# A change to a kernel

A Trainium2 kernel in raw Bass. Each change is traced through the code before it is run; then its result is given, and at the end why.

## The inputs

From the reference program:

~~~python
kernel_name = 'mk_adaln_ffn_d1_seqx_r4_26e5df'
_drawn_inputs = setup_inputs
def setup_inputs(seed: int=0):
    np.random.seed(seed)
    _w = jnp.asarray
    def _rec_inputs():
        import jax
        import jax.numpy as jnp
        _rk = jax.random.key(seed)
        x = -7.109e-05 + 0.9999 * jax.random.normal(jax.random.fold_in(_rk, 1), (128, 64, 1024), jnp.float32)
        _lenS = 64 - jax.random.randint(jax.random.fold_in(_rk, 7), (128,), 0, max(1, 64 // 4) + 1, jnp.int32)
        _lenS2 = 64 - jax.random.randint(jax.random.fold_in(_rk, 8), (128,), 0, max(1, 64 // 4) + 1, jnp.int32)
        itok_B_0_15 = jax.random.randint(jax.random.fold_in(_rk, 11), (128,), 0, 16, jnp.int32)
        return (x, itok_B_0_15)
    x, itok_B_0_15 = _rec_inputs()
    def _L0_cond_setup():
        import jax, jax.numpy as jnp
        import numpy as np
        B, C, T = (64, 64, 1024)
        S, D = (16, 64)
        key = jax.random.key(seed)
        k1, k2, k3 = jax.random.split(key, 3)
        x = jax.random.normal(k1, (B, C, T), dtype=jnp.float32)
        condition = jax.random.randint(k2, (B,), 0, S, dtype=jnp.int64)
        bound = float(np.sqrt(6.0 / C))
        weights = jax.random.uniform(k3, (S, C, D), dtype=jnp.float32, minval=-bound, maxval=bound)
        return {'x': x, 'condition': condition, 'weights': weights}
    _L0_cond_all = _L0_cond_setup()
    _L0_cond_in = {k: v for k, v in _L0_cond_all.items() if k in ('weights',)}
    del _L0_cond_all
    def _L0_ffn_setup():
        import jax, jax.numpy as jnp
        import numpy as np
        BATCH, TOK, DIM, OUT = (4, 512, 1024, 1024)
        E, R, TOP_K = (8, 16, 2)
        SCALING = 16.0 / R
        key = jax.random.key(seed)
        ks = jax.random.split(key, 6)
        return {'x': jax.random.normal(ks[0], (BATCH, TOK, DIM), dtype=jnp.float32), 'W_base': jax.random.normal(ks[1], (OUT, DIM), dtype=jnp.float32) / np.sqrt(DIM), 'b_base': jax.random.normal(ks[2], (OUT,), dtype=jnp.float32) * 0.01, 'W_gate': jax.random.normal(ks[3], (E, DIM), dtype=jnp.float32) * 0.01, 'A': jax.random.normal(ks[4], (E, R, DIM), dtype=jnp.float32) / np.sqrt(DIM), 'B': jax.random.normal(ks[5], (OUT, OUT // OUT * R * 0 + R), dtype=jnp.float32)[None].repeat(E, 0) * 0.0 + jax.random.normal(ks[5], (E, OUT, R), dtype=jnp.float32) * 0.02}
    _L0_ffn_all = _L0_ffn_setup()
    _L0_ffn_in = {k: v for k, v in _L0_ffn_all.items() if k in ('W_base', 'b_base', 'W_gate', 'A', 'B')}
    del _L0_ffn_all
    return {'x': x, 'itok_B_0_15': itok_B_0_15, 'L0_cond_weights': _L0_cond_in['weights'], 'L0_ffn_W_base': _L0_ffn_in['W_base'], 'L0_ffn_b_base': _L0_ffn_in['b_base'], 'L0_ffn_W_gate': _L0_ffn_in['W_gate'], 'L0_ffn_A': _L0_ffn_in['A'], 'L0_ffn_B': _L0_ffn_in['B']}
def setup_inputs(seed=0):
    import zlib
    import numpy as np
    out = dict(_drawn_inputs(seed))
    spreads = {}
    factors = {'L0_ffn_b_base': 8.0}
    for name, (base, spread) in spreads.items():
        noise = np.random.default_rng([zlib.crc32(name.encode()), seed]).standard_normal(out[name].shape)
        drawn = base * np.exp(spread * noise) if base else spread * noise
        out[name] = jnp.asarray(drawn.astype(out[name].dtype))
    for name, factor in factors.items():
        out[name] = (out[name] * factor).astype(out[name].dtype)
    return out
~~~

## The kernel

This version passes the check below. Parts that the changes do not touch are left out, as marked.

~~~python
from contextlib import ExitStack
import concourse.bass as bass
from concourse import mybir
F32 = mybir.dt.float32
F32R = mybir.dt.float32r
I32 = mybir.dt.int32
U32 = mybir.dt.uint32
BF16 = mybir.dt.bfloat16
ALU = mybir.AluOpType
ACT = mybir.ActivationFunctionType
P = 128
BANK = 512
BASE_COLS = [312, 448, 264]
L, Q, R = 0, 1, 2
B11, B21, B22, NT4, T1, T2, T3 = range(7)
A11, A12, A21, A22 = range(4)
TURN = 32
BLOCKS = (P // TURN) ** 2
WARM_UP = 10
def adaln_ffn(nc, x, x_t, cond, cond_w, w_t, b_t, b_base, out):
    ROWS, T = x.shape
    C, S, D = cond_w.shape
    ER, O = b_t.shape
    COLS = w_t.shape[1]
    HG = COLS - O
# ... lines 26 to 28 left out
    KT = T // P
    KH = KT // 2
    PAIRS = TILES // 2
    width = [n + HG * (c == L) for c, n in enumerate(BASE_COLS)]
    at = [sum(width[:c]) for c in range(3)]
# ... lines 34 to 36 left out
    NS = width[Q]
    assert C == D == P // 2 and ER == P and E == 8 and sum(BASE_COLS) == O and width[L] == NS <= BANK
    with ExitStack() as ctx:
        def sb(name, shape, dt=F32):
            return ctx.enter_context(nc.sbuf_tensor(name, shape, dt))
        def shared(name, other, shape):
            with nc.sbuf_tensor(name, shape, F32) as whole:
                pass
            return whole, sb(other, shape, F32R)
        def psum(name):
            return ctx.enter_context(nc.psum_tensor(name, [P, BANK], F32))
        def sem(name):
            return ctx.enter_context(nc.semaphore(name))
# ... lines 50 to 53 left out
        w_sum, w_lo = shared("w_sum", "w_lo", [P, 7, KH, NS])
# ... lines 55 to 58 left out
        bias = sb("bias", [P, COLS])
        ident = sb("ident", [P, P])
        expert = sb("expert", [P, E])
        raw = [sb(f"raw{j}", [P, KH, P]) for j in range(4)]
        a_hi = [sb(f"a_hi{j}", [P, KH, P], F32R) for j in range(4)]
        a_lo = [sb(f"a_lo{j}", [P, KH, P], F32R) for j in range(4)]
# ... lines 65 to 69 left out
        z_sum, z_lo = zip(*[shared(f"z_sum{t}", f"z_lo{t}", [P, COLS]) for t in range(2)])
        h_sb = sb("h_sb", [P, ER])
        top = sb("top", [P, 8])
        top_at = sb("top_at", [P, 8], U32)
        one = sb("one", [P, 2])
        zeros = sb("zeros", [P, BANK], BF16)
        e = sb("e", [P, 1])
        den = sb("den", [P, 1])
        e_inv = sb("e_inv", [P, 1])
# ... lines 79 to 85 stand in the diff
        ps_r = psum("ps_r")
        ps_out = [psum(f"ps_out{c}") for c in range(3)]
        ps_hwt = psum("ps_hwt")
        ps_expert, ps_eq1, ps_route = (ps_hwt[:, P + j * E:P + (j + 1) * E] for j in range(3))
        S2_AT, S3_AT, S1_AT = 0, 1, 2
        s2_hi, s2_lo, s2 = s_hi[S2_AT], s_lo[S2_AT], s_sum[S2_AT]
        s3_hi, s3_lo, s3 = s_hi[S3_AT], s_lo[S3_AT], s_sum[S3_AT]
        s1_hi, s1_lo, s1 = s_hi[S1_AT], s_lo[S1_AT], s_sum[S1_AT]
# ... lines 94 to 96 left out
        s_bias_in = sem("bias_in")
        s_r_in = [sem(f"r_in{j}") for j in range(4)]
        s_w_in = {g: [sem(f"w{g}_in{h}") for h in range(2)] for g in ("B11", "B21", "B12", "B22")}
# ... lines 100 to 111 left out
        s_w0_hi = {g: sem(f"{g}_hi_made") for g in ("B11", "B21", "B12", "B22")}
        s_w0_lo = {g: sem(f"{g}_lo_made") for g in ("B11", "B21", "B12", "B22")}
        s_t_sum = {t: sem(f"T{t}_summed") for t in (1, 2, 3, 4)}
        s_t_hi = {t: sem(f"T{t}_hi_made") for t in (1, 2, 3, 4)}
        s_t_lo = {t: sem(f"T{t}_lo_made") for t in (1, 2, 3, 4)}
        s_raw_in = [sem(f"raw{j}_in") for j in range(4)]
        s_a_hi = [sem(f"a{j}_hi_ready") for j in range(4)]
        s_a_lo = [sem(f"a{j}_lo_ready") for j in range(4)]
        s_s_sum = {j: sem(f"S{j}_summed") for j in (1, 2, 3, 4)}
        s_s_hi = {j: sem(f"S{j}_hi_ready") for j in (1, 2, 3, 4)}
        s_s_lo = {j: sem(f"S{j}_lo_ready") for j in (1, 2, 3, 4)}
        s_p = {j: sem(f"P{j}_summed") for j in (1, 2, 3, 4, 5, 6, 7)}
# ... lines 124 to 129 stand in the diff
        s_z_hi = [[sem(f"z{t}{c}_hi_ready") for c in range(3)] for t in range(2)]
        s_z_lo = [[sem(f"z{t}{c}_lo_ready") for c in range(3)] for t in range(2)]
        s_x_in = [sem(f"x_in{t}") for t in range(2)]
        s_seed = [sem(f"out{c}_seeded") for c in range(3)]
        s_bias_clear = sem("bias_clear")
# ... lines 135 to 137 left out
        s_mixed = [[sem(f"mixed{t}{c}") for c in range(3)] for t in range(2)]
# ... lines 139 to 147 left out
        s_hw = sem("hw_ready")
        s_hwt = sem("hwt_in_psum")
        s_turned = sem("hwt_blocks_turned")
        s_hwt_hi = sem("hwt_hi_ready")
        s_hwt_lo = sem("hwt_lo_ready")
# ... lines 153 to 158 stand in the diff
            return slice(base_at[c], base_at[c] + BASE_COLS[c])
        def ks(h):
            return slice(2 * h, 2 * h + 2)
        def as_f32(tile):
            return tile.bitcast(F32)
        def pairs(engine, first, step):
            first()
# ... lines 166 to 170 left out
        def _(sp):
            w_src = w_t.rearrange("(k p) n -> p k n", p=P)
            home = {"B11": (T1, 0, L), "B21": (NT4, 1, L), "B12": (T3, 0, Q), "B22": (T2, 1, Q)}
            def load_w(g):
                at_g, half, c = home[g]
                for h in range(2):
                    sp.dma_start(w_sum[:, at_g, ks(h), :],
                                 w_src[:, half * KH + 2 * h:half * KH + 2 * h + 2, cols(c)]).then_inc(s_w_in[g][h], 16)
            def load_r(j):
                sp.dma_start(r_raw[:, ks(j), :], w_src[:, ks(j), cols(R)]).then_inc(s_r_in[j], 16)
            def load_raw(p, j):
# ... lines 182 to 184 left out
                sp.dma_start(raw[j][:], src[:, half * KH:(half + 1) * KH, :]).then_inc(s_raw_in[j], 16)
            def load_x(p, t):
                sp.dma_start(o_sb[t][:], x[bass.ds((2 * p + t) * P, P), :]).then_inc(s_x_in[t], 16)
            def store(p, t):
                sp.wait_ge(s_out[t][(Q, R)[t]], p + 1)
                sp.dma_start(out[bass.ds((2 * p + t) * P, P), :], o_sb[t][:]).then_inc(s_stored[t], 16)
            load_raw(0, A11)
            load_r(0)
            load_raw(0, A21)
            load_r(1)
            load_w("B11")
            load_raw(0, A12)
            load_raw(0, A22)
            load_r(2)
            load_r(3)
            load_w("B21")
# ... lines 201 to 213 stand in the diff
            load_raw(1, A12)
            load_x(0, 1)
# ... lines 216 to 224 stand in the diff
                    sp.wait_ge(s_a_lo[A21], p + 1)
                    load_raw(p + 1, A21)
                    sp.wait_ge(s_a_lo[A22], p + 1)
# ... lines 228 to 238 stand in the diff
                load_x(p, 1)
            pairs(sp, lambda: step(1, False, True), step)
            for t, c in ((0, L), (0, R), (0, Q), (1, L), (1, Q), (1, R)):
                sp.wait_ge(s_out[t][c], PAIRS)
                sp.dma_start(out[(TILES - 2 + t) * P:(TILES - 1 + t) * P, base(c)], o_sb[t][:, base(c)])\
                    .then_inc(s_stored[t], 16)
            sp.wait_ge(s_stored[0], 16 * (PAIRS + 2))
            sp.wait_ge(s_stored[1], 16 * (PAIRS + 2))
        @block.gpsimd
        def _(pool):
            for t in range(2):
                pool.memset(as_f32(mix[t][:]), 0.0).then_inc(s_mix_clear, 1)
            pool.memset(ident[:], 0.0).then_inc(s_mix_clear, 1)
            pool.iota(expert[:], [[1, E]], base=0, channel_multiplier=0,
                      allow_small_or_imprecise_dtypes=True).then_inc(s_iota, 1)
            pool.wait_ge(s_mix_clear, 3)
            pool.affine_select(out=ident[:], in_=ident[:], compare_op=ALU.not_equal, fill=1.0, base=0,
                               pattern=[[-1, P]], channel_multiplier=1).then_inc(s_ident, 1)
            def a_rest(p, j):
# ... lines 258 to 264 stand in the diff
                pool.wait_ge(s_raw_in[A22], 16 * p + 16)
                if not early:
# ... lines 267 to 273 stand in the diff
                                   ALU.subtract).then_inc(s_s_sum[2], 1)
            def sum_s3(p, early=False):
                pool.wait_ge(s_raw_in[A11], 16 * p + 16)
                pool.wait_ge(s_raw_in[A21], 16 * p + 16)
                if not early:
# ... lines 279 to 285 stand in the diff
                for b in range(2):
                    c = pool.value_load(cond_sb[0:1, bass.ds(p * 4 + t * 2 + b, 1)], min_val=0, max_val=S - 1)
                    part = slice(b * C, (b + 1) * C)
                    if b == 1:
                        pool.wait_ge(s_mix_half[t], p + 1)
                    pool.tensor_copy(mix[t][part, :, b * D:(b + 1) * D],
                                     table[part, bass.ds(c, 1), :, :].rearrange("p a h d -> p (a h) d"))\
# ... lines 293 to 300 left out
            def prepare(p):
                a_rest(p, A11)
                a_rest(p, A12)
                sum_s3(p)
                sum_s1(p)
                s_rest(p, 3, s3[:], s3_hi, s3_lo)
                sum_s2(p)
# ... lines 308 to 330 stand in the diff
                a_rest(p, A22)
                pool.wait_ge(s_mixed[0][Q], p)
                fetch_mix(p, 0)
                s_rest(p, 4, raw[A12][:], s2_hi, s2_lo)
                pool.wait_ge(s_mixed[1][R], p)
                fetch_mix(p, 1)
                if not last:
                    prepare(p + 1)
            pairs(pool, first, step)
        @block.scalar
        def _(act):
            act.dma_start(cond_sb[:], cond).then_inc(s_cond_in, 16)
            act.wait_ge(s_one, 1)
            act.activation(e[:], one[:, 0:1], ACT.Exp).then_inc(s_warm, 1)
            def a_top(p, j):
# ... lines 346 to 352 stand in the diff
                act.copy(r_hi[:, ks(j), :], r_raw[:, ks(j), :]).then_inc(s_r_hi, 1)
            def w_top(g, to, at_g, h):
# ... lines 355 to 367 stand in the diff
                act.copy(ps_out[c][:, 0:width[c]], bias[:, cols(c)]).then_inc(s_seed[c], 1)
            def exps(i):
                act.wait_ge(s_top, i + 1)
# ... lines 371 to 377 stand in the diff
            a_top(0, A11)
            r_top(0)
            a_top(0, A21)
            r_top(1)
            for h in range(2):
                w_top("B11", B11, T1, h)
            a_top(0, A12)
            a_top(0, A22)
# ... lines 386 to 389 left out
            act.wait_ge(s_r_sum[0], 1)
            z_top(0, R, ps_r[:, 0:width[R]])
            act.wait_ge(s_r_sum[1], 1)
            z_top(1, R, ps_5[:, 0:width[R]])
            act.wait_ge(s_table_in, 32)
            act.copy(table[:, :, 0, :], table_raw[:]).then_inc(s_table_hi, 1)
# ... lines 396 to 405 left out
            act.wait_ge(s_bias_in, 48)
            seed(0, 0, L, True)
            seed(0, 0, R, True)
            seed(0, 0, Q, True)
            act.wait_ge(s_b_in, 16)
            act.copy(b_hi[:], b_raw[:]).then_inc(s_b_hi, 1)
# ... lines 412 to 417 stand in the diff
            a_top(1, A12)
            act.wait_ge(s_p[5], 1)
            z_top(1, Q, ps_r[:, 0:NS])
            seed(0, 1, L)
            seed(0, 1, R)
            seed(0, 1, Q)
            act.wait_ge(s_p[7], 1)
            a_top(1, A21)
# ... lines 426 to 468 stand in the diff
                hwt_top(2 * p - 1)
                act.wait_ge(s_p[2], p + 1)
                z_top(0, L, ps_1[:, 0:NS])
                act.wait_ge(s_r_sum[0], p + 1)
                z_top(0, R, ps_r[:, 0:width[R]])
                if not last:
                    a_top(p + 1, A11)
                seed(p, 0, L)
                if not last:
                    a_top(p + 1, A12)
                seed(p, 0, R)
                seed(p, 0, Q)
                exps(2 * p)
                if last:
                    finish(p)
                    return
                sum_top(p + 1, 3, s3[:], s3_hi)
# ... lines 486 to 493 stand in the diff
                a_top(p + 1, A21)
                a_top(p + 1, A22)
                seed(p, 1, L)
                seed(p, 1, R)
                seed(p, 1, Q)
            def finish(p):
# ... lines 500 to 506 stand in the diff
                exps(2 * p + 1)
                seed(p, 1, R)
                pe_hwt_top(5)
                act.wait_ge(s_r_sum[1], p + 1)
                z_top(1, R, ps_r[:, 0:width[R]])
            pairs(act, first, step)
        @block.vector
        def _(dve):
            dve.memset(zeros[:], 0.0).then_inc(s_zeros, 1)
            dve.memset(one[:], 1.0).then_inc(s_one, 1)
            dve.memset(bias[:, H_AT:L_AT + E], 0.0).then_inc(s_bias_clear, 1)
            def r_rest(j):
                dve.wait_ge(s_r_hi, j + 1)
                dve.tensor_tensor(r_lo[:, ks(j), :], r_raw[:, ks(j), :], as_f32(r_hi[:, ks(j), :]),
                                  ALU.subtract).then_inc(s_r_lo, 1)
            def w_rest(g, hi, lo, at_g, h):
                dve.wait_ge(s_w0_hi[g], h + 1)
                dve.tensor_tensor(w_target(lo)[:, ks(h), :], w_sum[:, at_g, ks(h), :],
# ... lines 525 to 532 stand in the diff
                dve.tensor_tensor(w_lo[:, at_g], w_sum[:, at_g], as_f32(w_hi[:, at_g]),
                                  ALU.subtract).then_inc(s_t_lo[t], 1)
            def z_rest(p, t, c, whole):
# ... lines 536 to 543 stand in the diff
            u2 = z_sum[0][:, cols(Q)]
            u3 = z_sum[1][:, cols(Q)]
            def turn_hw(i, parts=range(P // TURN)):
# ... lines 547 to 557 stand in the diff
                dve.tensor_tensor(o_sb[t][:, base(c)], (bank or ps_out[c])[:, 0:BASE_COLS[c]], o_sb[t][:, base(c)],
                                  ALU.add).then_inc(s_out[t][c], 1)
            def rank_experts(p, t, bank=ps_out[L]):
                i = 2 * p + t
                h, logits = bank[:, H_AT:L_AT], bank[:, L_AT:L_AT + E]
                dve.wait_ge(s_mixed[t][L], p + 1)
                dve.tensor_copy(h_sb[:, 0:ER // 2], h[:, 0:ER // 2]).then_inc(s_h, 1)
                dve.max(top[:], logits).then_inc(s_top, 1)
                dve.wait_ge(s_top, i + 1)
                dve.tensor_copy(h_sb[:, ER // 2:], h[:, ER // 2:]).then_inc(s_h, 1)
                dve.max_index(top_at[:], top[:], logits).then_inc(s_top_at, 1)
                dve.wait_ge(s_top_at, i + 1)
                for eq, j in ((eq0[:], 0), (ps_eq1, 1)):
                    dve.tensor_tensor(eq, ps_expert, top_at[:, j:j + 1].to_broadcast([P, E]),
                                      ALU.is_equal).then_inc(s_eq, 1)
            def weigh_experts(p, t):
                i = 2 * p + t
                dve.wait_ge(s_e, i + 1)
                dve.tensor_scalar(den[:], e[:], 1.0, None, ALU.add).then_inc(s_den, 1)
                dve.wait_ge(s_eq, 2 * i + 2)
                dve.scalar_tensor_tensor(ps_route, ps_eq1, e[:], eq0[:],
                                         ALU.mult, ALU.add).then_inc(s_route, 1)
                dve.wait_ge(s_den, i + 1)
                dve.reciprocal(e_inv[:], den[:]).then_inc(s_e_inv, 1)
                dve.wait_ge(s_h, 2 * i + 2)
                dve.wait_ge(s_route, i + 1)
                dve.wait_ge(s_e_inv, i + 1)
                dve.scalar_tensor_tensor(hw[:].rearrange("p (e r) -> p e r", e=E),
                                         h_sb[:].rearrange("p (e r) -> p e r", e=E), e_inv[:],
                                         ps_route.unsqueeze(2).to_broadcast([P, E, RANK]),
                                         ALU.mult, ALU.mult).then_inc(s_hw, 1)
# ... lines 589 to 598 left out
            for h in range(2):
                w_rest("B12", T3, None, T3, h)
            dve.wait_ge(s_table_hi, 1)
            dve.tensor_tensor(table[:, :, 1, :], table_raw[:], as_f32(table[:, :, 0, :]),
                              ALU.subtract).then_inc(s_table_lo, 1)
            z_rest(0, 0, L, ps_1[:, 0:NS])
            w_rest("B22", B22, B22, T2, 0)
            z_rest(0, 1, L, ps_6[:, 0:NS])
            w_rest("B22", B22, B22, T2, 1)
# ... lines 608 to 616 stand in the diff
            z_rest(0, 1, Q, ps_r[:, 0:NS])
# ... lines 618 to 664 stand in the diff
                output(p - 1, 1, Q)
                output(p - 1, 1, R)
                dve.wait_ge(s_p[7], p + 1)
                add(ps_6, p1, u3).then_inc(s_u3, 1)
                rank_experts(p, 0)
                weigh_experts(p, 0)
# ... lines 671 to 677 stand in the diff
                added_rest(p, 1, Q)
# ... lines 679 to 697 stand in the diff
                output(p, 0, Q)
            def finish(p):
                hwt_rest(2 * p)
                added_rest(p, 0, Q)
                rank_experts(p, 1, ps_6)
                weigh_experts(p, 1)
                output(p, 0, L)
# ... lines 705 to 713 left out
        def _(pe):
# ... lines 715 to 723 left out
            def strassen(bank, hi, lo, g, opens, halfway=None):
                return product(bank, hi, lo, w_hi[:, g], w_lo[:, g], opens, True, not opens, halfway)
            def plain_r(bank, t, half, opens, closes):
                part = slice(half * KH, (half + 1) * KH)
                return product(bank, a_hi[2 * t + half], a_lo[2 * t + half], r_hi[:, part], r_lo[:, part],
                               opens, closes)
            def mix_chunk(p, t, c, bank=None):
                pe.wait_ge(s_z_lo[t][c], p + 1)
                pe.wait_ge(s_mix[t], p + 1)
                pe.wait_ge(s_seed[c], 2 * p + t + 1)
                for q, (m, z) in enumerate(((0, z_hi), (0, z_lo), (1, z_hi))):
                    mm = pe.matmul((bank or ps_out[c])[:, 0:width[c]], mix[t][:, m, :], z[t][:, cols(c)],
                                   start=False, stop=(q == 2), skip_group_check=True)
                mm.then_inc(s_mixed[t][c], 1)
            def turn_hw(i):
                pe.wait_ge(s_hw, i + 1)
                pe.transpose(ps_hwt[:, 0:P], hw[:], ident[:]).then_inc(s_hwt, 1)
            def lora(t, c, bank=None):
                for q, (h, b) in enumerate(((hwt_hi, b_hi), (hwt_hi, b_lo), (hwt_lo, b_hi))):
                    mm = pe.matmul((bank or ps_out[c])[:, 0:BASE_COLS[c]], h[:], b[:, base(c)], start=False,
                                   stop=(q == 2), skip_group_check=True)
                mm.then_inc(s_out_mm[t][c], 1)
# ... lines 746 to 748 left out
            def first_r(bank, t, piece):
                half, j = piece // 2, piece % 2
                if j == 0:
                    pe.wait_ge(s_a_lo[2 * t + half], 1)
# ... lines 753 to 760 left out
            def first_q(bank, t, half, g, halfway=None):
                u_hi, u_lo = {"B11": (w_hi[:, B11], w_lo[:, B11]), "B21": (w_hi[:, B21], w_lo[:, B21]),
                              "B12": (w_hi[:, T3], w_hi[:, T2]), "B22": (w_hi[:, B22], w_lo[:, B22])}[g]
                a = 2 * t + half
                for k in range(KH):
                    if k == KH // 2 and halfway:
                        halfway()
                    if k % 2 == 0:
                        pe.wait_ge(s_w0_lo[g], k // 2 + 1)
                    for q, (u, v) in enumerate(((a_hi, u_hi), (a_hi, u_lo), (a_lo, u_hi))):
                        mm = pe.matmul(bank[:, 0:NS], u[a][:, k, :], v[:, k, :],
                                       start=(half == 0 and k == 0 and q == 0),
                                       stop=(half == 1 and k == KH - 1 and q == 2))
                return mm
# ... lines 775 to 785 left out
            pe.wait_ge(s_a_hi[A11], 1)
            pe.wait_ge(s_r_hi, 1)
            r_kind(0, 0, HH)
            pe.wait_ge(s_a_lo[A11], 1)
# ... lines 790 to 792 left out
            pe.wait_ge(s_a_hi[A21], 1)
# ... lines 794 to 799 left out
            pe.wait_ge(s_a_lo[A21], 1)
# ... lines 801 to 805 left out
            for j in range(2):
                pe.wait_ge(s_w0_hi["B11"], j + 1)
# ... lines 808 to 810 left out
                pe.wait_ge(s_w0_lo["B11"], j + 1)
# ... lines 812 to 817 left out
            first_r(ps_r, 0, 3).then_inc(s_r_sum[0], 1)
            first_r(ps_5, 1, 3).then_inc(s_r_sum[1], 1)
            first_q(ps_1, 0, 1, "B21").then_inc(s_p[2], 1)
            first_q(ps_6, 1, 1, "B21").then_inc(s_p[4], 1)
            pe.wait_ge(s_z_lo[1][R], 1)
            first_q(ps_5, 0, 0, "B12").then_inc(s_q_half, 1)
            pe.wait_ge(s_z_lo[0][R], 1)
            first_q(ps_r, 1, 0, "B12").then_inc(s_p[7], 1)
            mix_chunk(0, 0, L)
            first_q(ps_5, 0, 1, "B22").then_inc(s_p[3], 1)
            mix_chunk(0, 0, R)
            pe.wait_ge(s_ident, 1)
            first_q(ps_r, 1, 1, "B22", lambda: turn_hw(0)).then_inc(s_p[5], 1)
            pe.wait_ge(s_b_lo, 1)
            pe.wait_ge(s_hwt_lo, 1)
            lora(0, L)
            lora(0, R)
            mix_chunk(0, 0, Q)
            lora(0, Q)
# ... lines 837 to 883 stand in the diff
                plain_r(ps_r, 0, 1, False, True).then_inc(s_r_sum[0], 1)
                pe.wait_ge(s_hwt_lo, 2 * p)
# ... lines 886 to 903 stand in the diff
                else:
                    strassen(ps_5, s2_hi, s2_lo, B22, False).then_inc(s_p[3], 1)
                pe.wait_ge(s_a_lo[A21], p + 1)
                plain_r(ps_r, 1, 0, True, False)
                if not last:
                    plain_r(ps_r, 1, 1, False, True).then_inc(s_r_sum[1], 1)
                mix_chunk(p, 0, Q)
                pe.wait_ge(s_hwt_lo, 2 * p + 1)
# ... lines 912 to 917 left out
            plain_r(ps_r, 1, 1, False, True).then_inc(s_r_sum[1], 1)
            mix_chunk(p, 1, Q, ps_1)
            pe.wait_ge(s_hwt_lo, 2 * p + 2)
# ... lines 921 to 953 left out
~~~

## The check

Each version is built for the chip and then run in the instruction-level simulator with its race detector on. The run must end, and the outputs must be finite and agree with the reference within bounds. A version can fail by a data race, a semaphore race, a deadlock, NaN or inf, wrong values, a read of memory that it has not written, or a refusal by the build. The simulator fills memory that was never written with NaN and refuses most reads of bytes that still belong to an earlier tile. The race detector takes semaphore waits and drains, with what follows from them, as order. Queue order serves between TensorE's matmuls and transposes, except in the row-tile case below; on another engine it does not order a compute instruction's write after an earlier compute instruction's read, whatever the distance. It also counts as data races, when nothing orders them, two engines on one PSUM bank and 32-partition quadrant, reads included; two matmuls from different row tiles of one tiling mode into one bank and quadrant; and two Pool instructions in which different Q7 cores both read or both write the same 16 partitions, the cores being counted from each operand's start partition. A wait on an engine's compute instruction covers its earlier compute instructions. Most reads of SBUF or PSUM bytes last written under another tensor's name are refused, padding included.

## Change 1, to the kernel above

~~~diff
--- before.py
+++ after.py
@@ -79,7 +79,7 @@
         eq0 = sb("eq0", [P, E])
         hw = sb("hw", [P, ER])
         hwt_hi = sb("hwt_hi", [P, P], F32R)
-        hwt_sum, hwt_lo = shared("hwt_sum", "hwt_lo", [P, P])
+        hwt_lo = sb("hwt_lo", [P, P], F32R)
         ps_1 = psum("ps_1")
         ps_6 = psum("ps_6")
         ps_5 = psum("ps_5")
@@ -124,6 +124,7 @@
         s_r_sum = [sem(f"zR{t}_summed") for t in range(2)]
         s_q_half = sem("pair0_zaQ_half")
         s_p1_out = sem("P1_copied")
+        s_p3_in = sem("pair1_P3_added")
         s_u2 = sem("P1_P6_added")
         s_u3 = sem("P1_P6_P7_added")
         s_z_sum = {(t, c): sem(f"z{t}{c}_added") for t, c in ((0, Q), (1, L), (1, Q))}
@@ -153,6 +154,8 @@
         s_out_mm = [[sem(f"out{t}{c}_summed") for c in range(3)] for t in range(2)]
         s_out = [[sem(f"out{t}{c}_ready") for c in range(3)] for t in range(2)]
         s_stored = [sem(f"stored{t}") for t in range(2)]
+        added = {(1, L): ps_6[:, 0:NS], (0, Q): ps_5[:, 0:NS],
+                 (1, Q): z_sum[1][:, at[Q]:at[Q] + NS]}
         def cols(c):
             return slice(at[c], at[c] + width[c])
         def base(c):
@@ -201,13 +204,13 @@
             for b in range(2):
                 sp.dma_start(table_raw[b * C:(b + 1) * C], cond_w).then_inc(s_table_in, 16)
             load_w("B12")
+            for c in range(3):
+                sp.dma_start(bias[:, at[c]:at[c] + BASE_COLS[c]],
+                             b_base[:, base(c)].to_broadcast([P, BASE_COLS[c]])).then_inc(s_bias_in, 16)
             load_w("B22")
             for j in (A11, A21, A22):
                 sp.wait_ge(s_a_lo[j], 1)
                 load_raw(1, j)
-            for c in range(3):
-                sp.dma_start(bias[:, at[c]:at[c] + BASE_COLS[c]],
-                             b_base[:, base(c)].to_broadcast([P, BASE_COLS[c]])).then_inc(s_bias_in, 16)
             sp.dma_start(b_raw[:], b_t).then_inc(s_b_in, 16)
             load_x(0, 0)
             sp.wait_ge(s_a_lo[A12], 1)
@@ -216,9 +219,9 @@
             def step(p, last, first=False):
                 if first:
                     sp.wait_ge(s_a_lo[A11], 2)
-                elif not last:
-                    sp.wait_ge(s_s_sum[2], p - 1)
+                    sp.wait_ge(s_s_sum[3], 1)
                 if not last:
+                    sp.wait_ge(s_s_sum[2], p)
                     load_raw(p + 1, A11)
                 store(p - 1, 0)
                 if not last:
@@ -228,11 +231,8 @@
                     load_raw(p + 1, A22)
                 sp.wait_ge(s_stored[0], 16 * p)
                 load_x(p, 0)
-                if first:
-                    sp.wait_ge(s_a_lo[A12], 2)
-                elif not last:
-                    sp.wait_ge(s_s_lo[4], p - 1)
                 if not last:
+                    sp.wait_ge(s_s_lo[4], p)
                     load_raw(p + 1, A12)
                 store(p - 1, 1)
                 sp.wait_ge(s_stored[1], 16 * p)
@@ -258,7 +258,7 @@
                 pool.wait_ge(s_a_hi[j], p + 1)
                 pool.tensor_tensor(a_lo[j][:], raw[j][:], as_f32(a_hi[j][:]), ALU.subtract).then_inc(s_a_lo[j], 1)
             def s_rest(p, j, whole, hi, lo):
-                pool.wait_ge(s_s_hi[j], p - 1)
+                pool.wait_ge(s_s_hi[j], p)
                 pool.tensor_tensor(lo[:], whole, as_f32(hi[:]), ALU.subtract).then_inc(s_s_lo[j], 1)
             def sum_s1(p, early=False):
                 pool.wait_ge(s_raw_in[A21], 16 * p + 16)
@@ -267,7 +267,7 @@
                     pool.wait_ge(s_p[5], p)
                 pool.tensor_tensor(s1[:], raw[A21][:], raw[A22][:], ALU.add).then_inc(s_s_sum[1], 1)
             def sum_s2(p, early=False):
-                pool.wait_ge(s_s_sum[1], p - 1)
+                pool.wait_ge(s_s_sum[1], p)
                 if not early:
                     pool.wait_ge(s_p[3], p)
                 pool.tensor_tensor(s2[:], s1[:], raw[A11][:],
@@ -279,7 +279,7 @@
                     pool.wait_ge(s_p[7], p)
                 pool.tensor_tensor(s3[:], raw[A11][:], raw[A21][:], ALU.subtract).then_inc(s_s_sum[3], 1)
             def sum_s4(p):
-                pool.wait_ge(s_s_sum[2], p - 1)
+                pool.wait_ge(s_s_sum[2], p)
                 pool.wait_ge(s_a_lo[A12], p + 1)
                 pool.tensor_tensor(raw[A12][:], raw[A12][:], s2[:], ALU.subtract).then_inc(s_s_sum[4], 1)
             def fetch_mix(p, t):
@@ -308,23 +308,31 @@
                 sum_s4(p)
                 s_rest(p, 2, s2[:], s2_hi, s2_lo)
                 s_rest(p, 1, s1[:], s1_hi, s1_lo)
+            sum_s1(1, True)
             a_rest(1, A11)
+            sum_s2(1, True)
+            sum_s3(1, True)
             a_rest(1, A12)
-            a_rest(1, A21)
-            a_rest(1, A22)
+            sum_s4(1)
             def first():
+                s_rest(1, 1, s1[:], s1_hi, s1_lo)
+                a_rest(1, A21)
+                a_rest(1, A22)
                 pool.wait_ge(s_mixed[0][Q], 1)
                 fetch_mix(1, 0)
                 pool.wait_ge(s_mixed[1][R], 1)
                 fetch_mix(1, 1)
-                sum_s3(2, True)
-                sum_s1(2, True)
+                s_rest(1, 2, s2[:], s2_hi, s2_lo)
+                s_rest(1, 3, s3[:], s3_hi, s3_lo)
+                s_rest(1, 4, raw[A12][:], a_hi[A12], a_lo[A12])
                 a_rest(2, A11)
                 a_rest(2, A12)
-                sum_s2(2, True)
+                sum_s1(2)
+                sum_s2(2)
                 sum_s4(2)
+                sum_s3(2)
+                s_rest(2, 2, s2[:], s2_hi, s2_lo)
                 s_rest(2, 3, s3[:], s3_hi, s3_lo)
-                s_rest(2, 2, s2[:], s2_hi, s2_lo)
                 s_rest(2, 1, s1[:], s1_hi, s1_lo)
             def step(p, last):
                 a_rest(p, A21)
@@ -346,7 +354,7 @@
                 act.wait_ge(s_raw_in[j], 16 * p + 16)
                 act.copy(a_hi[j][:], raw[j][:]).then_inc(s_a_hi[j], 1)
             def sum_top(p, j, whole, hi):
-                act.wait_ge(s_s_sum[j], p - 1)
+                act.wait_ge(s_s_sum[j], p)
                 act.copy(hi[:], whole).then_inc(s_s_hi[j], 1)
             def r_top(j):
                 act.wait_ge(s_r_in[j], 16)
@@ -355,13 +363,17 @@
                 act.wait_ge(s_w_in[g][h], 16)
                 act.copy(w_hi[:, to, ks(h), :], w_sum[:, at_g, ks(h), :]).then_inc(s_w0_hi[g], 1)
             def t_top(t, at_g):
-                act.wait_ge(s_t_sum[t], 1)
+                act.wait_ge(s_t_sum[t], 2 if t == 1 else 1)
                 act.copy(w_hi[:, at_g], w_sum[:, at_g]).then_inc(s_t_hi[t], 1)
             def z_top(t, c, whole):
                 act.copy(z_hi[t][:, cols(c)], whole).then_inc(s_z_hi[t][c], 1)
-            def added_top(p, t, c):
-                act.wait_ge(s_z_sum[t, c], p - 1)
-                z_top(t, c, z_sum[t][:, cols(c)])
+            def added_top(p, t, c, whole=None):
+                act.wait_ge(s_z_sum[t, c], p)
+                z_top(t, c, whole if whole is not None else added[t, c])
+            def p1_out(p):
+                act.wait_ge(s_p[1], p + 1)
+                act.wait_ge(s_mixed[1][L], p)
+                act.copy(z_sum[1][:, cols(L)], ps_1[:, 0:NS]).then_inc(s_p1_out, 1)
             def seed(p, t, c, first=False):
                 if not first:
                     act.wait_ge(s_out[1 - t][c], p + t)
@@ -371,7 +383,7 @@
                 act.activation(e[:], top[:, 0:1], ACT.Exp, bias=top[:, 1:2], scale=-1.0).then_inc(s_e, 1)
             def hwt_top(i):
                 act.wait_ge(s_turned, BLOCKS * (i - 2))
-                act.copy(hwt_hi[:], hwt_sum[:]).then_inc(s_hwt_hi, 1)
+                act.copy(hwt_hi[:], ps_hwt[:, 0:P]).then_inc(s_hwt_hi, 1)
             def pe_hwt_top(n):
                 act.wait_ge(s_hwt, n)
                 act.copy(hwt_hi[:], ps_hwt[:, 0:P]).then_inc(s_hwt_hi, 1)
@@ -412,6 +424,7 @@
             exps(0)
             act.wait_ge(s_q_half, 1)
             a_top(1, A11)
+            sum_top(1, 1, s1[:], s1_hi)
             pe_hwt_top(1)
             act.wait_ge(s_p[3], 1)
             z_top(0, Q, ps_5[:, 0:NS])
@@ -426,43 +439,43 @@
             a_top(1, A22)
             exps(1)
             def first():
+                p1_out(1)
+                pe_hwt_top(2)
+                t_top(1, T1)
+                sum_top(1, 2, s2[:], s2_hi)
                 act.wait_ge(s_p[2], 2)
                 z_top(0, L, ps_1[:, 0:NS])
-                pe_hwt_top(2)
-                t_top(1, T1)
+                sum_top(1, 3, s3[:], s3_hi)
+                t_top(2, T2)
                 seed(1, 0, L)
+                act.wait_ge(s_r_sum[0], 2)
+                sum_top(1, 4, raw[A12][:], a_hi[A12])
+                seed(1, 0, R)
                 seed(1, 0, Q)
-                seed(1, 0, R)
-                act.wait_ge(s_p[7], 2)
-                t_top(2, T2)
+                z_top(0, R, ps_r[:, 0:width[R]])
+                t_top(4, NT4)
+                act.wait_ge(s_r_sum[1], 2)
+                z_top(1, R, ps_5[:, 0:width[R]])
                 exps(2)
+                t_top(3, T3)
+                pe_hwt_top(3)
+                a_top(2, A11)
                 act.wait_ge(s_p[3], 2)
-                z_top(0, Q, ps_6[:, 0:NS])
-                t_top(3, T3)
-                act.wait_ge(s_r_sum[0], 2)
-                z_top(0, R, ps_r[:, 0:width[R]])
-                pe_hwt_top(3)
-                t_top(4, NT4)
-                a_top(2, A11)
                 a_top(2, A12)
-                act.wait_ge(s_p[5], 2)
-                z_top(1, Q, ps_5[:, 0:NS])
+                a_top(2, A21)
+                sum_top(2, 2, s2[:], s2_hi)
                 sum_top(2, 3, s3[:], s3_hi)
-                sum_top(2, 2, s2[:], s2_hi)
+                added_top(1, 0, Q, ps_r[:, 0:NS])
+                seed(1, 1, L)
+                added_top(1, 1, Q)
+                added_top(1, 1, L)
+                seed(1, 1, R)
                 sum_top(2, 1, s1[:], s1_hi)
-                seed(1, 1, L)
                 act.wait_ge(s_p[4], 2)
-                z_top(1, L, ps_1[:, 0:NS])
-                seed(1, 1, R)
+                a_top(2, A22)
                 seed(1, 1, Q)
-                act.wait_ge(s_r_sum[1], 2)
-                z_top(1, R, ps_r[:, 0:width[R]])
-                a_top(2, A21)
-                a_top(2, A22)
             def step(p, last):
-                act.wait_ge(s_p[1], p + 1)
-                act.wait_ge(s_mixed[1][L], p)
-                act.copy(z_sum[1][:, cols(L)], ps_1[:, 0:NS]).then_inc(s_p1_out, 1)
+                p1_out(p)
                 exps(2 * p - 1)
                 act.wait_ge(s_p[6], p + 1)
                 sum_top(p, 4, raw[A12][:], s2_hi)
@@ -486,8 +499,8 @@
                 added_top(p, 1, Q)
                 sum_top(p + 1, 1, s1[:], s1_hi)
                 added_top(p, 1, L)
+                added_top(p, 0, Q)
                 hwt_top(2 * p)
-                added_top(p, 0, Q)
                 sum_top(p + 1, 2, s2[:], s2_hi)
                 act.wait_ge(s_r_sum[1], p + 1)
                 z_top(1, R, ps_r[:, 0:width[R]])
@@ -500,7 +513,7 @@
                 act.wait_ge(s_z_lo[0][L], p + 1)
                 act.copy(ps_1[:, 0:NS], bias[:, cols(Q)]).then_inc(s_seed[Q], 1)
                 added_top(p, 1, Q)
-                added_top(p, 1, L)
+                added_top(p, 1, L, z_sum[1][:, cols(L)])
                 act.copy(ps_6[:, 0:NS], bias[:, cols(L)]).then_inc(s_seed[L], 1)
                 pe_hwt_top(4)
                 added_top(p, 0, Q)
@@ -525,8 +538,8 @@
                                   as_f32(w_hi[:, hi, ks(h), :]), ALU.subtract).then_inc(s_w0_lo[g], 1)
             def w_target(lo):
                 return w_hi[:, T2] if lo is None else w_lo[:, lo]
-            def t_sum(t, to, one_at, other_at):
-                dve.tensor_tensor(w_sum[:, to], w_sum[:, one_at], w_sum[:, other_at],
+            def t_sum(t, to, one_at, other_at, part=slice(0, KH)):
+                dve.tensor_tensor(w_sum[:, to, part, :], w_sum[:, one_at, part, :], w_sum[:, other_at, part, :],
                                   ALU.subtract).then_inc(s_t_sum[t], 1)
             def t_rest(t, at_g):
                 dve.wait_ge(s_t_hi[t], 1)
@@ -536,8 +549,8 @@
                 dve.wait_ge(s_z_hi[t][c], p + 1)
                 dve.tensor_tensor(z_lo[t][:, cols(c)], whole, as_f32(z_hi[t][:, cols(c)]),
                                   ALU.subtract).then_inc(s_z_lo[t][c], 1)
-            def added_rest(p, t, c):
-                z_rest(p, t, c, z_sum[t][:, cols(c)])
+            def added_rest(p, t, c, whole=None):
+                z_rest(p, t, c, whole if whole is not None else added[t, c])
             def add(bank, other, to):
                 return dve.tensor_tensor(to, bank[:, 0:NS], other, ALU.add)
             p1 = z_sum[1][:, cols(L)]
@@ -547,11 +560,11 @@
                 dve.wait_ge(s_hw, i + 1)
                 for c in parts:
                     for r in range(P // TURN):
-                        dve.transpose(hwt_sum[c * TURN:(c + 1) * TURN, r * TURN:(r + 1) * TURN],
+                        dve.transpose(ps_hwt[c * TURN:(c + 1) * TURN, r * TURN:(r + 1) * TURN],
                                       hw[r * TURN:(r + 1) * TURN, c * TURN:(c + 1) * TURN]).then_inc(s_turned, 1)
-            def hwt_rest(i, whole=ps_hwt[:, 0:P]):
+            def hwt_rest(i):
                 dve.wait_ge(s_hwt_hi, i + 1)
-                dve.tensor_tensor(hwt_lo[:], whole, as_f32(hwt_hi[:]), ALU.subtract).then_inc(s_hwt_lo, 1)
+                dve.tensor_tensor(hwt_lo[:], ps_hwt[:, 0:P], as_f32(hwt_hi[:]), ALU.subtract).then_inc(s_hwt_lo, 1)
             def output(p, t, c, bank=None):
                 dve.wait_ge(s_x_in[t], 16 * p + 16)
                 dve.wait_ge(s_out_mm[t][c], p + 1)
@@ -608,9 +621,12 @@
             dve.wait_ge(s_iota, 1)
             dve.tensor_copy(ps_expert, expert[:]).then_inc(s_expert, 1)
             rank_experts(0, 0)
+            dve.wait_ge(s_w0_lo["B11"], 2)
+            dve.wait_ge(s_w0_lo["B12"], 2)
+            t_sum(1, T1, T3, T1, ks(0))
+            weigh_experts(0, 0)
             dve.wait_ge(s_b_hi, 1)
             dve.tensor_tensor(b_lo[:], b_raw[:], as_f32(b_hi[:]), ALU.subtract).then_inc(s_b_lo, 1)
-            weigh_experts(0, 0)
             hwt_rest(0)
             z_rest(0, 0, Q, ps_5[:, 0:NS])
             output(0, 0, L)
@@ -618,47 +634,60 @@
             output(0, 0, R)
             output(0, 0, Q)
             rank_experts(0, 1)
+            t_sum(1, T1, T3, T1, ks(1))
             weigh_experts(0, 1)
-            dve.wait_ge(s_w0_lo["B11"], 2)
-            t_sum(1, T1, T3, T1)
-            dve.wait_ge(s_w0_lo["B12"], 2)
-            t_sum(3, T3, T2, T3)
             def first():
-                z_rest(1, 0, L, ps_1[:, 0:NS])
+                dve.wait_ge(s_t_sum[1], 2)
+                t_sum(3, T3, T2, T3)
                 hwt_rest(1)
-                dve.wait_ge(s_t_sum[1], 1)
                 dve.wait_ge(s_t_sum[3], 1)
                 dve.wait_ge(s_w0_lo["B22"], 2)
                 t_sum(2, T2, T2, T1)
+                z_rest(1, 0, L, ps_1[:, 0:NS])
                 for c in (L, Q, R):
                     output(0, 1, c)
                 dve.wait_ge(s_t_sum[2], 1)
                 dve.wait_ge(s_w0_lo["B21"], 2)
                 t_sum(4, NT4, NT4, T2)
-                rank_experts(1, 0)
-                weigh_experts(1, 0)
-                t_rest(1, T1)
-                z_rest(1, 0, Q, ps_6[:, 0:NS])
                 dve.wait_ge(s_t_sum[4], 1)
                 t_rest(2, T2)
                 z_rest(1, 0, R, ps_r[:, 0:width[R]])
+                rank_experts(1, 0)
+                weigh_experts(1, 0)
+                z_rest(1, 1, R, ps_5[:, 0:width[R]])
+                t_rest(1, T1)
                 hwt_rest(2)
-                dve.wait_ge(s_t_sum[3], 1)
+                dve.wait_ge(s_p1_out, 1)
+                dve.wait_ge(s_p[6], 2)
+                add(ps_6, p1, u2).then_inc(s_u2, 1)
                 t_rest(3, T3)
-                z_rest(1, 1, Q, ps_5[:, 0:NS])
-                for c in (L, R, Q):
-                    output(1, 0, c)
                 t_rest(4, NT4)
-                z_rest(1, 1, L, ps_1[:, 0:NS])
-                z_rest(1, 1, R, ps_r[:, 0:width[R]])
+                dve.wait_ge(s_p[7], 2)
+                add(ps_6, p1, u3).then_inc(s_u3, 1)
+                dve.wait_ge(s_p[3], 2)
+                dve.wait_ge(s_u2, 1)
+                add(ps_1, u2, u2).then_inc(s_p3_in, 1)
+                dve.wait_ge(s_p[5], 2)
+                dve.wait_ge(s_p3_in, 1)
+                add(ps_5, u2, ps_r[:, 0:NS]).then_inc(s_z_sum[0, Q], 1)
+                output(1, 0, L)
+                added_rest(1, 0, Q, ps_r[:, 0:NS])
+                dve.wait_ge(s_u3, 1)
+                add(ps_5, u3, u3).then_inc(s_z_sum[1, Q], 1)
+                output(1, 0, R)
+                added_rest(1, 1, Q)
+                dve.wait_ge(s_p[4], 2)
+                add(ps_6, p1, added[1, L]).then_inc(s_z_sum[1, L], 1)
+                added_rest(1, 1, L)
+                output(1, 0, Q)
             def step(p, last):
                 rank_experts(p - 1, 1)
                 weigh_experts(p - 1, 1)
                 turn_hw(2 * p - 1)
-                dve.wait_ge(s_p1_out, p - 1)
+                dve.wait_ge(s_p1_out, p)
                 dve.wait_ge(s_p[6], p + 1)
                 add(ps_6, p1, u2).then_inc(s_u2, 1)
-                hwt_rest(2 * p - 1, hwt_sum[:])
+                hwt_rest(2 * p - 1)
                 z_rest(p, 0, L, ps_1[:, 0:NS])
                 z_rest(p, 0, R, ps_r[:, 0:width[R]])
                 output(p - 1, 1, L)
@@ -671,7 +700,7 @@
                 if not last:
                     turn_hw(2 * p, (0,))
                 dve.wait_ge(s_p[5], p + 1)
-                dve.wait_ge(s_u3, p - 1)
+                dve.wait_ge(s_u3, p)
                 add(ps_5, u3, u3).then_inc(s_z_sum[1, Q], 1)
                 if not last:
                     turn_hw(2 * p, (1,))
@@ -679,19 +708,19 @@
                 if not last:
                     turn_hw(2 * p, (2,))
                 dve.wait_ge(s_p[4], p + 1)
-                add(ps_6, p1, p1).then_inc(s_z_sum[1, L], 1)
-                if not last:
-                    turn_hw(2 * p, (3,))
-                added_rest(p, 1, L)
-                if not last:
-                    hwt_rest(2 * p, hwt_sum[:])
+                add(ps_6, p1, p1 if last else added[1, L]).then_inc(s_z_sum[1, L], 1)
+                if last:
+                    added_rest(p, 1, L, p1)
                 dve.wait_ge(s_p[3], p + 1)
-                dve.wait_ge(s_u2, p - 1)
-                add(ps_5, u2, u2).then_inc(s_z_sum[0, Q], 1)
+                dve.wait_ge(s_u2, p)
+                add(ps_5, u2, added[0, Q]).then_inc(s_z_sum[0, Q], 1)
                 if last:
                     finish(p)
                     return
+                turn_hw(2 * p, (3,))
                 added_rest(p, 0, Q)
+                hwt_rest(2 * p)
+                added_rest(p, 1, L)
                 z_rest(p, 1, R, ps_r[:, 0:width[R]])
                 output(p, 0, L)
                 output(p, 0, R)
@@ -837,47 +866,54 @@
             mix_chunk(0, 1, L)
             def first():
                 pe.wait_ge(s_a_lo[A11], 2)
-                first_q(ps_1, 0, 0, "B11").then_inc(s_p[1], 1)
+                strassen(ps_1, a_hi[A11], a_lo[A11], B11, True).then_inc(s_p[1], 1)
                 mix_chunk(0, 1, Q)
                 mix_chunk(0, 1, R)
+                turn_hw(1)
+                pe.wait_ge(s_p1_out, 1)
                 pe.wait_ge(s_a_lo[A12], 2)
-                first_q(ps_1, 0, 1, "B21").then_inc(s_p[2], 1)
-                turn_hw(1)
-                first_q(ps_6, 0, 0, "B12")
+                strassen(ps_1, a_hi[A12], a_lo[A12], B21, False).then_inc(s_p[2], 1)
                 pe.wait_ge(s_hwt_lo, 2)
                 for c in (L, Q, R):
                     lora(1, c)
-                pe.wait_ge(s_a_lo[A21], 2)
-                first_q(ps_5, 1, 0, "B12").then_inc(s_p[7], 1)
-                mix_chunk(1, 0, L)
-                first_q(ps_6, 0, 1, "B22").then_inc(s_p[3], 1)
                 plain_r(ps_r, 0, 0, True, False)
                 plain_r(ps_r, 0, 1, False, True).then_inc(s_r_sum[0], 1)
-                turn_hw(2)
+                pe.wait_ge(s_a_lo[A21], 2)
+                plain_r(ps_5, 1, 0, True, False)
+                mix_chunk(1, 0, L)
+                pe.wait_ge(s_a_lo[A22], 2)
+                plain_r(ps_5, 1, 1, False, True).then_inc(s_r_sum[1], 1)
+                pe.wait_ge(s_s_lo[4], 1)
+                strassen(ps_1, a_hi[A12], a_lo[A12], B22, True).then_inc(s_p[3], 1)
+                pe.wait_ge(s_s_lo[2], 1)
+                pe.wait_ge(s_t_lo[2], 1)
+                strassen(ps_6, s2_hi, s2_lo, T2, True, lambda: turn_hw(2)).then_inc(s_p[6], 1)
+                mix_chunk(1, 0, R)
+                pe.wait_ge(s_s_lo[1], 1)
+                pe.wait_ge(s_t_lo[1], 1)
+                pe.wait_ge(s_z_lo[1][R], 2)
+                strassen(ps_5, s1_hi, s1_lo, T1, True).then_inc(s_p[5], 1)
+                pe.wait_ge(s_s_lo[3], 1)
+                pe.wait_ge(s_t_lo[3], 1)
+                pe.wait_ge(s_u2, 1)
+                strassen(ps_6, s3_hi, s3_lo, T3, False).then_inc(s_p[7], 1)
+                pe.wait_ge(s_hwt_lo, 3)
+                lora(0, L)
+                lora(0, R)
+                pe.wait_ge(s_t_lo[4], 1)
+                pe.wait_ge(s_u3, 1)
+                strassen(ps_6, a_hi[A22], a_lo[A22], NT4, False).then_inc(s_p[4], 1)
                 mix_chunk(1, 0, Q)
-                pe.wait_ge(s_a_lo[A22], 2)
-                first_q(ps_5, 1, 1, "B22").then_inc(s_p[5], 1)
-                mix_chunk(1, 0, R)
-                pe.wait_ge(s_hwt_lo, 3)
-                for c in (L, R, Q):
-                    lora(0, c)
-                first_q(ps_1, 1, 0, "B11").then_inc(s_p[6], 1)
-                first_q(ps_1, 1, 1, "B21").then_inc(s_p[4], 1)
-                pe.wait_ge(s_z_lo[0][R], 2)
-                plain_r(ps_r, 1, 0, True, False)
-                plain_r(ps_r, 1, 1, False, True).then_inc(s_r_sum[1], 1)
-                pe.wait_ge(s_z_lo[1][L], 2)
-                for t in (1, 2, 3, 4):
-                    pe.wait_ge(s_t_lo[t], 1)
+                lora(0, Q)
             def step(p, last):
                 pe.wait_ge(s_a_lo[A11], p + 1)
                 strassen(ps_1, a_hi[A11], a_lo[A11], B11, True).then_inc(s_p[1], 1)
                 mix_chunk(p - 1, 1, L)
-                pe.wait_ge(s_s_lo[2], p - 1)
+                pe.wait_ge(s_s_lo[2], p)
                 strassen(ps_6, s2_hi, s2_lo, T2, True).then_inc(s_p[6], 1)
                 mix_chunk(p - 1, 1, Q)
                 mix_chunk(p - 1, 1, R)
-                pe.wait_ge(s_p1_out, p - 1)
+                pe.wait_ge(s_p1_out, p)
                 pe.wait_ge(s_a_lo[A12], p + 1)
                 strassen(ps_1, a_hi[A12], a_lo[A12], B21, False).then_inc(s_p[2], 1)
                 plain_r(ps_r, 0, 0, True, False)
@@ -886,18 +922,18 @@
                 lora(1, L)
                 lora(1, Q)
                 lora(1, R)
-                pe.wait_ge(s_s_lo[3], p - 1)
-                pe.wait_ge(s_u2, p - 1)
+                pe.wait_ge(s_s_lo[3], p)
+                pe.wait_ge(s_u2, p)
                 strassen(ps_6, s3_hi, s3_lo, T3, False).then_inc(s_p[7], 1)
                 mix_chunk(p, 0, L)
-                pe.wait_ge(s_s_lo[1], p - 1)
+                pe.wait_ge(s_s_lo[1], p)
                 strassen(ps_5, s1_hi, s1_lo, T1, True).then_inc(s_p[5], 1)
                 mix_chunk(p, 0, R)
                 pe.wait_ge(s_a_lo[A22], p + 1)
-                pe.wait_ge(s_u3, p - 1)
+                pe.wait_ge(s_u3, p)
                 strassen(ps_6, a_hi[A22], a_lo[A22], NT4, False).then_inc(s_p[4], 1)
-                pe.wait_ge(s_s_lo[4], p - 1)
-                pe.wait_ge(s_z_sum[1, Q], p - 1)
+                pe.wait_ge(s_s_lo[4], p)
+                pe.wait_ge(s_z_sum[1, Q], p)
                 if last:
                     strassen(ps_5, s2_hi, s2_lo, B22, False, lambda: turn_hw(2 * p)).then_inc(s_p[3], 1)
                     mix_chunk(p, 1, L, ps_6)
~~~

### Trace

1. The hunks in order, with no judgement:
   - Allocation: `hwt_sum` goes and `hwt_lo` becomes a plain tensor.
   - New semaphore `s_p3_in`.
   - New map `added`: (1,L) is ps_6, (0,Q) is ps_5, (1,Q) is z_sum[1].
   - SP: the bias load moves earlier. `step` now waits on `s_s_sum[2] >= p` and `s_s_lo[4] >= p`, plus `s_s_sum[3] >= 1` in the first pair.
   - Pool: counts shift from p-1 to p. S1 to S4 of pair 1 are formed, and the order in `first()` is new.
   - ACT: count shifts, `t_top(1)` waits for 2, `p1_out` is factored out, `hwt_top` reads ps_hwt, and `first()` is rewritten.
   - DVE: `t_sum` is split, `turn_hw` writes ps_hwt, `first()` is rewritten with U2/U3 sums, and `step` stores sums in ps_5/ps_6.
   - PE: `first()` becomes a Strassen pair.

2. DVE transposes into PSUM. `dve.transpose(ps_hwt[c * TURN:...` writes fp32, a 4-byte dtype, which the Trainium skill's PSUM page allows for VectorE. Could ACT read the bank while DVE uses it? At p=2, `turn_hw(3)` brings `s_turned` to 16 and `hwt_top(3)` waits for 16*(3-2)=16. DVE then touches only ps_6 and z_sum until `hwt_rest(3)`, which waits `s_hwt_hi >= 4`. `turn_hw(4)` brings the count to 32, which is what `hwt_top(4)` waits for. Between them DVE works on ps_5 only.

3. Does a DVE write of ps_hwt follow its own read of ps_hwt unordered? `hwt_rest(3)` precedes `weigh_experts(2,0)`, whose `s_hw` is awaited by `turn_hw(4)`. A wait on that later DVE instruction covers the earlier read. `hwt_rest(4)` precedes `weigh_experts(2,1)` and `turn_hw(5)` in the same way.

4. Sums kept in banks. `add(ps_5, u2, added[0, Q])` leaves the sum in ps_5 with one PSUM input. PE next opens ps_5 in the following pair, after `mix_chunk(p,0,Q)`, which waits `s_z_lo[0][Q] >= p+1`. That comes after both the ACT and DVE reads. For ps_6, `mix_chunk(p,1,L)` stands before the next `strassen(ps_6, s2_hi...)`, and it waits `s_z_lo[1][L] >= p+1`. ACT reads each bank before `s_z_hi`, and DVE reads after it. These places are ordered.

5. Aliases. z_sum and z_lo share bytes. `p1_out(1)` waits `s_mixed[1][L] >= 1`, so the matmuls have read z_lo[1] L. DVE adds read p1 under the z_sum name that ACT wrote. `added_rest(1,1,L)` overwrites those bytes after `s_z_hi[1][L]`, which follows `s_z_sum[1, L]` and so the last p1 read.

6. `first()` and ps_r, ps_1. The sum for (0,Q) goes to ps_r. `z_rest(1,0,R)` has read ps_r earlier, and `dve.wait_ge(s_p3_in, 1)` covers it. PE's P3 reopens ps_1 after `mix_chunk(1, 0, L)`, so both readers of P1+P2 are done. S4 overwrites a_hi[A12] after `s_r_sum[0] >= 2`, which covers P2 and the plain product. The pair-2 copy of A12 waits `s_p[3] >= 2`, and that of A22 waits `s_p[4] >= 2`.

7. Weights. `t_sum(1, ..., ks(0))` waits both w0_lo counts of 2. T3 waits `s_t_sum[1] >= 2`, so its overwrite of T3 follows the reads by T1. T2 waits T3, T4 waits T2, and `t_rest(2)` waits T4 before overwriting the shared bytes.

8. S operands for pair 2. `sum_s2(2)` waits `s_p[3] >= 2`, yet s2_hi is read by P6, which PE issues after P3. Is s2 overwritten under P6? `sum_s1(2)` stands before it on Pool and waits `s_p[5] >= 2`. P5 comes after P6 on PE, and matmuls complete in program order. `sum_s3(2)` waits `s_p[7] >= 2`, which covers s3.

9. Raw tiles, pair 1 to pair 2. SP at p=1 waits `s_a_lo[A11] >= 2`, `s_s_sum[3] >= 1` and `s_s_sum[2] >= 1`, then loads raw[A11] for pair 2. The pair-1 readers are the A11 copy, its rest, S2(1) and S3(1), and all are covered. raw[A21] and raw[A22] are covered by `s_a_lo >= 2`, since the Pool sums stand before `a_rest(1,A21)`. raw[A12] is covered by `s_s_lo[4] >= 1`.

10. Raw tiles, pair 2 to pair 3. There are 8192 rows, so 64 tiles and 32 pairs, and p=2 is not last. SP runs `sp.wait_ge(s_s_sum[2], p)` with p=2, then `load_raw(3, A11)` into raw[A11]. Its `s_s_sum[3]` wait is under `if first:` and is absent here. Pool's `first()` now issues `sum_s1(2)`, `sum_s2(2)`, `sum_s4(2)`, `sum_s3(2)`. `sum_s2(2)` is the second increment of `s_s_sum[2]`, so SP is released there. `sum_s3(2)` reads afterwards: `pool.tensor_tensor(s3[:], raw[A11][:], raw[A21][:], ALU.subtract)`.

11. Does another wait order this load after S3(2)? Late in p=1, SP waits on `s_a_lo[A21] >= 2`, `s_a_lo[A22] >= 2`, `s_stored[0] >= 16`, `s_s_lo[4] >= 1`, `s_out[1][R] >= 1` and `s_stored[1] >= 16`. All belong to pairs 0 and 1. None reaches a Pool instruction after `sum_s2(2)`. The load helper's lines 182 to 184 are left out; no printed line adds a wait there. On the other side, `sum_s3(2)` waits `s_raw_in[A11] >= 48`, which the pair-2 load already met, and `s_p[7] >= 2`. It may sit waiting on P7 while SP has already been released. Nothing holds the DMA back.

12. Middle and last trips. `prepare(p+1)` issues `sum_s3`, `sum_s1`, `s_rest(3)`, then `sum_s2`. From pair 3 on, `s_s_sum[2] >= p` therefore covers the S3 read. The last pair loads no raw tile. In the removed order, `sum_s3(2, True)` also stood before `sum_s2(2, True)`. Only pair 2 lost that cover.

13. Weighing. The bank moves and aliases close on their waits. One place stays open: the pair-3 DMA write of raw[A11] against Pool's pair-2 S3 read. No order exists on any schedule, so the race detector should report it even if the values survive. The semaphore threshold of 48 is already met, so a semaphore race is less likely to come first. The forecast is a data race.

Verdict before the run: it fails with a data race (chance of passing: 6 in 100).

### Result

The version failed with a data race.

~~~text
RaceCondition: Single-core race (core 0)
READ(raw0) without proper synchronization with prior op WRITE(raw0) that updates raw0_in to 64, but this READ only waited on raw0_in >= 48. The prior op is SDMA packets on HWDGE queue of SP (qSPDynamicHW) engines 0,1,2,3,4,5,6,7,8,9,10,11,12,13,14,15 (#36 on engine 0).
Prior Instruction I-116 :  SP DMACopy out=[dt.float32@raw0_set:[[512, 128], [1, 512]], R64[SP_bcreg0_lo:SP_bcreg0_hi]] in=[dt.float32@in_x_t_set:R[SP_tmp_114][[1024, 128], [1, 512]], R64[SP_bcreg0_lo:SP_bcreg0_hi]] queue=qSPDynamicHW mode=Copy oob_is_err=True cce_op=AluOpType.bypass single_packet=False ant_dge_precooked=True  update:S[raw0_in]+=16
Current Instruction I-415 :  PL TensorTensor wait:S[P7_summed]>=2 out=[dt.float32@s_sum1_set:[[512, 128], [1, 512]]] in=[dt.float32@raw0_set:[[512, 128], [1, 512]], dt.float32@raw2_set:[[512, 128], [1, 512]]] op=AluOpType.subtract  update:S[S3_summed]++1
~~~

## Trying a fix

Step 10 found this fault. I-415 is S3(2), whose wait on `raw0_in` is 48. I-116 is SP's `load_raw(3, A11)`, whose increment makes 64. The repair must hold that load behind S3(2) by making SP's `s_s_sum[3]` wait recur with count `p`.

~~~diff
--- before.py
+++ after.py
@@ -220,6 +220,6 @@
                 if first:
                     sp.wait_ge(s_a_lo[A11], 2)
-                    sp.wait_ge(s_s_sum[3], 1)
                 if not last:
+                    sp.wait_ge(s_s_sum[3], p)
                     sp.wait_ge(s_s_sum[2], p)
                     load_raw(p + 1, A11)
~~~

S3 increments once per pair from pair 1, so count `p` names the last reader of the tile about to be loaded. S3(2) needs only pair-2 loads already issued and P7 of pair 1, so no cycle appears. S3(p+1) needs the load behind the wait, so its increment is ordered. In later pairs the wait repeats what S2 already gives. The main risk is a second fault in the rewritten first pair. Chance of passing: 82 in 100.

The patched version passed the check.

The patched version passed, which confirms the cure in the simulator; it was not run on a chip. The forecast says S3(2) "needs only pair-2 loads already issued and P7 of pair 1", but on Pool it also stands behind `sum_s1(2)`, which waits `s_p[5] >= 2`, and the rest of `first()` before it. It also says that count `p` names the last reader of the tile, but `prepare` puts `sum_s2` after `sum_s3` from pair 3 on, so there the last Pool reader is S2, which the other wait covers. The pair-3 load now starts only after S3(2), its last reader. Putting `sum_s3(2)` before `sum_s2(2)` would also serve, untested.

## Why change 1 failed

The check's rule decides: a wait on an engine's compute instruction covers its earlier compute instructions, not a later read on that engine. Before the change, `sum_s3(2, True)` preceded `sum_s2(2, True)` on Pool, so SP's wait on S2 covered the S3 read.

A chip is exposed too (not run): the DMA may overwrite the operand while S3(2) is held on P7. The Trainium skill's page on DMA says semaphore waits happen on the issuing sequencer, not in the DMA engines.

The trace in hindsight. The verdict was right. Step 10 found the lost order, and step 11 checked that no other printed SP wait supplied it. Step 12 correctly limits the gap to pair 2: pair 1 has its own S3 wait, and `prepare` puts `sum_s3` before `sum_s2`. Step 11 rested partly on the omitted lines of `load_raw`; the reported race shows that they supplied no protecting order. The patched version's pass settles the doubts of steps 2 to 9 for the simulator only: of the lines they cite, the patch alters only the S3 wait of step 9, which still asks for 1 at p=1.

To carry over. When compute instructions that read one buffer are reordered, recheck the waits that free the buffer for its next DMA: together they must cover every reader in every pair, including the hand-written transition between the first pairs and the steady loop.
